# A change to a kernel

A Trainium2 kernel in raw Bass. Each change is traced through the code before it is run; then its result is given, and at the end why.

## The inputs

From the reference program:

~~~python
kernel_name = 'mk_gnn_ffn_d1_gnn_r32_57d9bd'
~~~

The reference program's inputs, by name, type and shape:

~~~text
x: float32 [3125, 256]
src: int32 [53125]
dst: int32 [53125]
edge_type_16: int32 [53125]
edge_weight1: float32 [53125, 1]
L0_gnn_weight: float32 [16, 256, 256]
L0_ffn_Wr: float32 [256, 8]
L0_ffn_br: float32 [8]
L0_ffn_W1: float32 [8, 256, 512]
L0_ffn_b1: float32 [8, 512]
L0_ffn_W2: float32 [8, 512, 256]
L0_ffn_b2: float32 [8, 256]
L0_ffn_gamma: float32 [256]
L0_ffn_beta: float32 [256]
~~~

## The kernel

This version passes the check below. Parts that the changes do not touch are left out, as marked.

~~~python
import numpy as np
import concourse.bass as bass
from concourse import mybir
from contextlib import ExitStack
F32 = mybir.dt.float32
F32R = mybir.dt.float32r
I32 = mybir.dt.int32
U32 = mybir.dt.uint32
ALU = mybir.AluOpType
ACT = mybir.ActivationFunctionType
AX = mybir.AxisListType
P = 128
N_NODES, D = 3125, 256
N_RELS = 16
N_EDGES = 53125
N_EXPERTS, D_FF, TOP_K = 8, 512, 2
LN_EPS = 1e-5
CAPACITY = float(-(-N_NODES * 5 // (4 * N_EXPERTS)))
KH = D // P
OFF = P // 2
NT = -(-(N_NODES + OFF) // P)
LAST = N_NODES + OFF - (NT - 1) * P
CHUNK = 512
NCH = -(-N_EDGES // CHUNK)
CT = CHUNK // P
TAIL = N_EDGES - (NCH - 1) * CHUNK
NO_NODE = 1 << 19
N_TILES = NCH * CT
GT = 3
NGR = -(-N_TILES // GT)
WINS = (11, 15, 17)
PLACE = (0, 5, 11)
# ... lines 33 to 35 left out
RN = 3 * P
RW = RN + GN
FRONT = 32
# ... lines 39 to 43 left out
def last_node(g):
    return min(PACE * g + drift(g) + GN - 1, N_NODES - 1 + GN)
# ... lines 46 to 67 stand in the diff
NF = D_FF // P
NQ = TOP_K * NF
NU = NQ // 2
ACOLS = NG * TG
KEYS = P * N_RELS
NEWTON = 11
assert NT % 2 == 1 and NG == 13
# ... lines 75 to 80 stand in the diff
        base = [16512]
        def region(nbytes):
            at = base[0]
            base[0] = at + -(-nbytes // 32) * 32
            assert base[0] <= nc.sbuf_usable_end, base[0]
            return at
        def at(name, shape, dtype, offset):
            return nc.alloc_sbuf_tensor_at(name, shape, dtype, offset=offset)
        def sb(name, shape, dtype=F32):
# ... lines 90 to 110 stand in the diff
        mean_sum = sb("mean_sum", [P, KH, NT])
        mean = sb("mean", [P, KH])
        rt = sb("rt", [1, 16, N_EXPERTS])
        warm = sb("warm", [1, 2])
# ... lines 115 to 122 left out
        stat2 = sb("stat2", [P, 2, 6])
        mv2 = sb("mv2", [P, 2, 2])
# ... lines 125 to 128 left out
        y2 = sb("y2", [P, 2])
# ... lines 130 to 144 left out
        fl_col = sb("fl_col", [P, 2])
        norm_flat = norm_col[:].rearrange("p c j -> p (c j)")
        idx_flat = idx_col[:].rearrange("p c j -> p (c j)")
# ... lines 148 to 155 stand in the diff
        src_rows = at("src_rows", [NCH, CHUNK], I32, r_rows)
        rel_rows = at("rel_rows", [NCH, CHUNK], I32, r_rows + 2048)
# ... lines 158 to 168 left out
        agg = ring[:, FRONT:FRONT + KH * N_RELS * RW].rearrange("p (h r n) -> p h r n", h=KH, r=N_RELS)
# ... lines 170 to 178 left out
        fb_agg = at("fb_agg", [P, KH, N_RELS, P], F32, r_agg)
# ... lines 180 to 185 left out
        fb_zero = at("fb_zero", [P, P], F32, r_agg + 47104)
        fb_idx = at("fb_idx", [P, CT], I32, r_agg + 47616)
        fb_stat = at("fb_stat", [P, 6], F32, r_agg + 47648)
# ... lines 189 to 194 stand in the diff
        lo = at("lo", [P, 2 * GT, D], F32R, r_edge + 18432)
        sel = at("sel", [P, 2, GT, WK], F32R, r_edge + 24576)
        w1_all = at("w1_all", [P, N_EXPERTS, KH, D_FF], F32, r_edge)
        z = at("z", [P, 2, 2, D], F32, r_edge)
        o = at("o", [P, 2, 2, D], F32, r_edge + 4096)
        ps = ctx.enter_context(nc.psum_tensor("ps", [P, 8, 512], F32))
        bank = [ps[:, i, :] for i in range(8)]
# ... lines 202 to 208 stand in the diff
        stat1_ready, mv1_ready, rstd1_ready, nb1_ready, xn_ready = (
            sem("stat1_ready"), sem("mv1_ready"), sem("rstd1_ready"), sem("nb1_ready"), sem("xn_ready"))
        xn_stored = sem("xn_stored")
        floats_ready, meta_tp, idx_ready_sem, meta_copied, dve_meta = (
            sem("floats_ready"), sem("meta_tp"), sem("idx_copied"), sem("meta_copied"), sem("dve_meta"))
        dst_ready, w0_ps, flag_cols, places_ready, keys_ready, flag_ready = (
# ... lines 215 to 218 left out
        summed, carried, evacuated, crossed = sem("summed"), sem("carried"), sem("evacuated"), sem("crossed")
        transformed = sem("transformed")
        x1_ready, stat2_ready, mv2_ready, root_ready, rec_ready, m_ready, y_ready = (
            sem("x1_ready"), sem("stat2_ready"), sem("mv2_ready"), sem("root_ready"), sem("rec_ready"),
            sem("m_ready"), sem("y_ready"))
        xl_ready, xl_tp, xlt_ready = sem("xl_ready"), sem("xl_tp"), sem("xlt_ready")
        fb_const, fb_step, fb_gathered = sem("fb_const"), sem("fb_step"), [sem(f"fb_gathered{k}") for k in range(CT)]
        fb_split_hi, fb_split_lo, fb_sel_ready, fb_summed = (
            sem("fb_split_hi"), sem("fb_split_lo"), sem("fb_sel_ready"), sem("fb_summed"))
        fb_evac, fb_transformed, fb_x, fb_ln, fb_xl, fb_tp, fb_xlt, fb_keys, fb_kept, fb_closed = (
            sem("fb_evac"), sem("fb_transformed"), sem("fb_x"), sem("fb_ln"), sem("fb_xl"), sem("fb_tp"),
            sem("fb_xlt"), sem("fb_keys"), sem("fb_kept"), sem("fb_closed"))
        mean_ready, logits_ready, route, exp_done = sem("mean_ready"), sem("logits_ready"), sem("route"), sem("exp_done")
        idx_ready = sem("idx_ready")
        w1_in_sem = sem("w1_in")
# ... lines 234 to 248 left out
        full = LAST // 16 * 16
        def tiles_of(g):
            return range(GT * g, min(GT * g + GT, N_TILES))
        def sums(g):
# ... lines 253 to 258 stand in the diff
        def flat(a):
            return a.rearrange("(c e) -> c e", e=CHUNK)
        def rows_in(t0, t1):
            return x_in[t0 * P - OFF:t1 * P - OFF, :].rearrange("(t p) d -> p t d", p=P)
        @block.sync
        def _(sp):
            for b, (t0, t1) in enumerate(XBLOCKS):
                if b == 0:
                    sp.dma_start(x[OFF:P, 0, :], x_in[0:P - OFF, :]).then_inc(x_in_sem[0], 16)
                first, end = max(t0, 1), min(t1, NT - 1)
# ... lines 269 to 271 left out
            sp.dma_start(x[full:LAST, NT - 1, :], x_in[N_NODES - LAST + full:N_NODES, :]).then_inc(x_in_sem[-1], 16)
            for b, (t0, t1) in enumerate(XBLOCKS):
                sp.wait_ge(xn_ready, t1)
                if b == 0:
# ... lines 276 to 298 stand in the diff
                sp.dma_start(w2_raw[:, k * NF:(k + 1) * NF, :], w2_in.rearrange("e (j p) d -> e p j d", p=P)[e]
                             ).then_inc(w2_got[k], 16)
                sp.dma_start(b2_pair[0:1, k, :], b2_in[bass.ds(e, 1), :]).then_inc(b2_got, 16)
            def store_out(gi, b):
                sp.wait_ge(o_ready, gi + 1)
                sp.dma_start(out[bass.ds(gi * TG - OFF, TG), :].rearrange("(s p) d -> p s d", p=P),
                             o[:, b, :, :]).then_inc(out_written[b], 16)
# ... lines 306 to 316 stand in the diff
            sp.dma_start(out[N_NODES - LAST + full:N_NODES, :], o[full:LAST, 0, 0, :]).then_inc(out_written[0], 16)
            sp.wait_ge(out_written[0], 16 * (NG // 2) + 48)
            sp.wait_ge(out_written[1], 16 * (NG // 2))
        @block.gpsimd
        def _(pool):
# ... lines 322 to 330 left out
            nc.gpsimd.memset(norm_rows[cut:NCH, :], 0.0).then_inc(rows_filled, 1)
# ... lines 332 to 337 stand in the diff
            nc.gpsimd.affine_select(out=ident[:], in_=ident[:], compare_op=ALU.not_equal, fill=1.0, base=0,
                                    pattern=[[-1, P]], channel_multiplier=1).then_inc(ident_ready, 1)
            nc.gpsimd.memset(ones[:], 1.0)
# ... lines 341 to 361 left out
            general = pool.value_load(flag[0:1, 0:1], min_val=0, max_val=1)
# ... lines 363 to 369 stand in the diff
                nc.gpsimd.tensor_copy(fb_iota[:], fb_int[:]).then_inc(fb_const, 1)
                with pool.Fori(0, NT) as t:
                    with pool.Fori(0, NCH) as c:
# ... lines 373 to 384 left out
                pool.wait_ge(fb_xlt, KH * NT + KH)
            def rstd_pool(var, out_ap, n, half, ready, step_at, count=1):
# ... lines 387 to 402 stand in the diff
            nc.gpsimd.tensor_copy(xs_hi[:, 0, :, :], acc[:, :, 0:TG]).then_inc(xshi_ready, 1)
            nc.gpsimd.tensor_copy(xs_hi[:, 1, :, :], acc[:, :, TG:2 * TG]).then_inc(xshi_ready, 1)
            for k in range(TOP_K):
                pool.wait_ge(w2hi_ready, k + 1)
                half = slice(k * NF, k * NF + NF)
                nc.gpsimd.tensor_tensor(w2_lo[:, half, :], w2_raw[:, half, :], w2_hi[:, half, :].bitcast(F32),
                                        ALU.subtract).then_inc(w2lo_ready, 1)
# ... lines 410 to 416 stand in the diff
                    pool.wait_ge(ffn1_done, gi * NU + NU)
# ... lines 418 to 426 stand in the diff
            step(2, 0)
            with pool.Fori(1, 5) as i:
# ... lines 429 to 433 left out
        def _(act):
# ... lines 435 to 441 stand in the diff
                nc.scalar.dma_start(rows[cut:end, :], flat(src[cut * CHUNK:end * CHUNK])).then_inc(here, 16)
                nc.scalar.dma_start(rows[end:NCH, 0:TAIL], src[end * CHUNK:N_EDGES].unsqueeze(0)).then_inc(here, 16)
# ... lines 444 to 476 left out
            def evacuate(gr):
                n = GN_LAST if gr == NGR - 1 else GN
                window = sums(gr)[:, :, 0:n * N_RELS].rearrange("p h (n r) -> p h r n", r=N_RELS)
# ... lines 480 to 490 stand in the diff
                                     ).then_inc(root_ready, 1)
            def keep(t):
                act.wait_ge(xl_tp, t + 1)
                for h in range(KH):
                    nc.scalar.activation(acc[:, h, t * P:(t + 1) * P], bank[6][:, h * P:(h + 1) * P], ACT.Copy,
                                         accum_out=mean_sum[:, h, t:t + 1]).then_inc(xlt_ready, 1)
            for gr in range(NGR):
# ... lines 498 to 500 left out
                for t in range(NT):
                    if gr == DONE_AT[t] + 3:
# ... lines 503 to 508 stand in the diff
                for t in range(NT):
# ... lines 510 to 517 stand in the diff
                    nc.scalar.activation(warm[:, 0:1], ident[0:1, 0:1], ACT.Exp)
                if DONE_AT[t] + 6 >= NGR:
                    keep(t)
            act.wait_ge(flag_ready, 1)
            general = act.value_load(flag[0:1, 0:1], min_val=0, max_val=1)
            with act.If(general):
                with act.Fori(0, NT) as t:
                    with act.Fori(0, NCH) as c:
                        for k in range(CT):
# ... lines 527 to 529 left out
                            nc.scalar.activation(fb_hi[:], fb_gath[:, k, :], ACT.Copy,
                                                 scale=norm_col[:, bass.ds(c, 1), k]).then_inc(fb_split_hi, 1)
                    act.wait_ge(fb_closed, t + 1)
                    for b in range(8):
                        cols = slice(b % 4 * 32, b % 4 * 32 + 32)
# ... lines 535 to 543 stand in the diff
                                             accum_out=mean_sum[:, h, bass.ds(t, 1)]).then_inc(fb_xlt, 1)
            act.wait_ge(route, 2)
            nc.scalar.activation(rt[:, 2, :], rt[:, 0, :], ACT.Exp, bias=rt[:, 1, 0:1], accum_out=rt[:, 3, 0:1]
# ... lines 547 to 594 left out
        def _(dve):
# ... lines 596 to 732 left out
            def carry(gr):
                at0 = dve.value_load(place0[0:1, gr:gr + 1], min_val=0, max_val=RN - 1)
                dve.wait_ge(summed, gr + 1)
                dve.wait_ge(evacuated, gr)
# ... lines 737 to 753 stand in the diff
                V.bn_aggr(mv2[:, t % 2, :], stat2[:, t % 2, :]).then_inc(mv2_ready, 1)
# ... lines 755 to 764 left out
            def refined(t):
                b = slice(t % 2, t % 2 + 1)
                dve.wait_ge(m_ready, t + 1)
                V.scalar_tensor_tensor(out=y2[:, b], in0=m2[:, b], scalar=1.5, in1=rec2[:, b], op0=ALU.add,
                                       op1=ALU.mult).then_inc(y_ready, 1)
# ... lines 770 to 776 stand in the diff
                choose(gr)
# ... lines 778 to 796 left out
                for t in range(NT):
                    if gr == DONE_AT[t] + 2:
                        add_messages(t)
                    if gr == DONE_AT[t] + 3:
# ... lines 801 to 806 stand in the diff
                    if gr == DONE_AT[t] + 3:
# ... lines 808 to 814 stand in the diff
                if DONE_AT[t] + 3 >= NGR:
# ... lines 816 to 818 left out
                    refine(t)
                if DONE_AT[t] + 4 >= NGR:
                    refined(t)
                    normalise(t)
            def reciprocal_root(t, var, ve, y, m):
                n = [0]
                def then(ins):
                    n[0] += 1
# ... lines 827 to 834 left out
                assert n[0] == NEWTON
            dve.wait_ge(flag_ready, 1)
# ... lines 837 to 844 stand in the diff
                    with dve.Fori(0, NCH) as c:
                        for k in range(CT):
# ... lines 847 to 851 left out
                            V.scalar_tensor_tensor(out=fb_lo[:], in0=fb_gath[:, k, :], scalar=norm_col[:, bass.ds(c, 1), k],
                                                   in1=fb_hi[:].bitcast(F32), op0=ALU.mult, op1=ALU.subtract
                                                   ).then_inc(fb_split_lo, 1)
# ... lines 855 to 861 stand in the diff
                    nop_waits(dve)
                    V.bn_stats(fb_stat[:], tile).then_inc(fb_ln, 1)
                    dve.wait_ge(fb_ln, t * (NEWTON + 3) + 2)
# ... lines 865 to 871 stand in the diff
                dve.wait_ge(fb_xlt, KH * NT + KH)
# ... lines 873 to 929 left out
            def residual(gi, b, n):
                if not isinstance(gi, int) or gi >= 2:
                    dve.wait_ge(o_ready, gi - 1)
                dve.wait_ge(xlb_ready, gi + 1)
# ... lines 934 to 940 stand in the diff
                    V.bn_stats(stat[:, s, :], z[:, b, s, :]).then_inc(stat3_ready, 1)
                dve.wait_ge(stat3_ready, gi * 2 + n)
                nop_waits(dve)
                for s in range(n):
                    last = V.bn_aggr(mv3[:, b, s, :], stat[:, s, :])
                last.then_inc(mv3_ready, 1)
            def norm_out(gi, b, n):
                dve.wait_ge(rstd3_ready, gi + 1)
                dve.wait_ge(xb_ready, gi + 1)
                for s in range(n):
                    V.scalar_tensor_tensor(out=z[:, b, s, :], in0=z[:, b, s, :], scalar=mv3[:, b, s, 0:1],
                                           in1=gamma[:], op0=ALU.subtract, op1=ALU.mult).then_inc(zg_ready, 1)
                if not isinstance(gi, int) or gi >= 2:
                    dve.wait_ge(out_written[b], gi * 8 - 8 if b else gi * 8 + 16)
                for s in range(n):
# ... lines 956 to 962 stand in the diff
            for u in range(NU):
                gelu_lo(0, 0, u)
            dve.wait_ge(b2_ps, 1)
            V.tensor_copy(b2c[:], bank[6][:, 0:D]).then_inc(b2_ready, 1)
# ... lines 967 to 988 left out
        def _(pe):
# ... lines 990 to 992 left out
            def split_product(out_ap, a_hi, a_lo, b_hi, b_lo, first, last):
                mm(out_ap, a_lo, b_hi, start=first, stop=False)
                mm(out_ap, a_hi, b_lo, start=False, stop=False)
                return mm(out_ap, a_hi, b_hi, start=False, stop=last)
# ... lines 997 to 1016 left out
            def sum_group(gr):
# ... lines 1018 to 1021 left out
                for i, j in enumerate(tiles):
                    pe.wait_ge(lo_ready, j + 1)
                    first, last = i == 0, i == len(tiles) - 1
                    n = WINS[i] * N_RELS
                    cols = slice(PLACE[i] * N_RELS, PLACE[i] * N_RELS + n)
                    for part in (hi, lo):
                        for h in range(KH):
                            done = mm(sums(gr)[:, h, cols], part[:, j % (2 * GT), h * P:(h + 1) * P],
# ... lines 1030 to 1065 stand in the diff
                if gr == 2:
                    pe.wait_ge(consts_in, 48)
# ... lines 1068 to 1075 stand in the diff
            pe.wait_ge(flag_ready, 1)
            general = pe.value_load(flag[0:1, 0:1], min_val=0, max_val=1)
            with pe.If(general):
                pe.wait_ge(fb_const, 2)
                pe.wait_ge(xlt_ready, KH * NT + KH)
                with pe.Fori(0, NT) as t:
# ... lines 1082 to 1084 left out
                    with pe.Fori(0, NCH) as c:
                        for k in range(CT):
# ... lines 1087 to 1089 left out
                            for part in (fb_hi, fb_lo):
                                for b in range(8):
                                    h = b // 4
                                    last = mm(bank[b], part[:, h * P:(h + 1) * P], fb_sel[:, b % 4 * 512:b % 4 * 512 + 512],
                                              start=False, stop=False)
                            last.then_inc(fb_summed, 1)
                    for b in range(8):
# ... lines 1097 to 1105 stand in the diff
                        last = nc.tensor.transpose(bank[1][:, h * P:(h + 1) * P],
                                                   fb_row[:, h * P:(h + 1) * P], ident[:])
                    last.then_inc(fb_tp, 1)
            pe.wait_ge(mean_ready, 1)
            pe.wait_ge(b1t_ready, 1)
            for h in range(KH):
                last = mm(bank[5][0:1, 0:N_EXPERTS], mean[:, h:h + 1], wr[:, h, :], start=h == 0, stop=h == KH - 1)
# ... lines 1113 to 1115 left out
            def ffn1(gi, b):
                pe.wait_ge(xslo_ready, gi + 1)
                for u in range(NU):
# ... lines 1119 to 1121 left out
                    for v in range(2):
                        k, f = divmod(2 * u + v, NF)
                        for kh in range(KH):
                            cols = slice(f * P, (f + 1) * P)
# ... lines 1126 to 1157 left out
def build(nc, shapes):
    args = [nc.dram_tensor(f"in_{n}_dram", s, d, kind="ExternalInput").ap() for n, (s, d) in shapes.items()]
    args.append(nc.dram_tensor("out_0_dram", (N_NODES, D), F32, kind="ExternalOutput").ap())
# ... lines 1161 to 1169 left out
~~~

## The check

Each version is built for the chip and then run in the instruction-level simulator with its race detector on. The run must end, and the outputs must be finite and agree with the reference within bounds. A version can fail by a data race, a semaphore race, a deadlock, NaN or inf, wrong values, a read of memory that it has not written, or a refusal by the build. The simulator fills memory that was never written with NaN and refuses most reads of bytes that still belong to an earlier tile.

## Change 1, to the kernel above

~~~diff
--- before.py
+++ after.py
@@ -46,22 +46,22 @@
 GROUPS_FOR = [min([g for g in range(1, NGR) if first_node(g) + OFF >= P * (t + 1)] + [NGR]) for t in range(NT)]
 TILES_BEFORE = [max(0, int(last_node(g) + OFF - RN) // P + 1) if last_node(g) + OFF >= RN else 0 for g in range(NGR)]
 CROSSES = [int(PACE * g + drift(g) + GN + OFF) // RN > int(max(0, first_node(g)) + OFF) // RN for g in range(NGR)]
-UNITS = N_RELS * KH
-PER_GROUP = 6
+CHUNKS = ((0, 3), (3, 6), (6, 9), (9, 12), (12, 16))
+NC = len(CHUNKS)
+MOST = max(b - a for a, b in CHUNKS)
+N_CHUNKS = NT * NC
 def plan():
     at, out = 0, []
     for g in range(NGR):
-        start = at
-        while at < NT * UNITS and at - start < PER_GROUP and GROUPS_FOR[at // UNITS] < g + (at < UNITS):
-            at += 1
-        out.append((start, at))
-    out.append((at, NT * UNITS))
-    return out
-PLAN = plan()
+        ready = at < N_CHUNKS and GROUPS_FOR[at // NC] < g
+        out.append(at if ready else None)
+        at += ready
+    return out, at
+CHUNK_WITH, N_INSIDE = plan()
 FIRST_CHECK = 20
 CHECK_TILE = next(t for t in range(NT) if GROUPS_FOR[t] > FIRST_CHECK + 12)
-DONE_AT = [next(g for g in range(NGR + 1) if PLAN[g][1] >= (t + 1) * UNITS) for t in range(NT)]
-assert all(TILES_BEFORE[g] == 0 or DONE_AT[TILES_BEFORE[g] - 1] <= g for g in range(NGR))
+DONE_AT = [CHUNK_WITH.index(t * NC + NC - 1) if t * NC + NC <= N_INSIDE else NGR for t in range(NT)]
+assert all(TILES_BEFORE[g] == 0 or DONE_AT[TILES_BEFORE[g] - 1] <= g + 1 for g in range(NGR))
 XBLOCKS = ((0, 3), (3, 8), (8, 14), (14, 19), (19, 23), (23, NT))
 TG = 2 * P
 NG = -(-NT * P // TG)
@@ -75,6 +75,8 @@
 def gnn_ffn(nc, x_in, src_in, dst_in, rel_in, norm_in, w_in, wr_in, br_in, w1_in, b1_in, w2_in, b2_in,
             gamma_in, beta_in, out):
     xn_d = nc.dram_tensor("xn_d", [NT * P - OFF, D], F32, kind="Internal").ap()
+    x1_d = nc.dram_tensor("x1_d", [NT * P, D], F32, kind="Internal").ap()
+    xl_d = nc.dram_tensor("xl_d", [NT * P, D], F32, kind="Internal").ap()
     xn_tiles = xn_d[P - OFF:, :].rearrange("(t p) d -> p t d", p=P)
     ctx = ExitStack()
     with ctx:
@@ -90,21 +92,20 @@
             return at(name, shape, dtype, region(4 * int(np.prod(shape[1:]))))
         def sem(name):
             return ctx.enter_context(nc.semaphore(name))
-        x = sb("x", [P, NT, D])
-        acc = sb("acc", [P, KH, ACOLS])
-        r_xl = region(4 * 2 * NG * D)
-        xl = at("xl", [P, 2 * NG, D], F32, r_xl)
-        r_check = r_xl + 4 * 16 * D
+        r_acc = region(4 * KH * ACOLS)
+        acc = at("acc", [P, KH, ACOLS], F32, r_acc)
+        r_check = r_acc + 4 * 12 * P
         w0 = at("w0", [P, NGR], F32, r_check)
         b1_rows = at("b1_rows", [N_EXPERTS * NF, P], F32, r_check + 576)
         fl = at("fl", [P, 2, N_TILES], F32, r_check + 1088)
-        fl_row = at("fl_row", [1, 8, NGR + 1], F32, r_check + 4416)
+        fl_row = at("fl_row", [1, 8, NGR + 1], F32, r_check + 4 * ACOLS)
+        assert 1088 + 4 * 2 * N_TILES <= 4 * 13 * P - 4 * P and 4 * 8 * (NGR + 1) <= 4 * 13 * P - 4 * P
+        xt = sb("xt", [P, 3, D])
+        xl = sb("xl", [P, 2, D])
         ident = sb("ident", [P, P])
         ones = sb("ones", [P, P])
         minus_half = sb("minus_half", [P, 6])
         eps = sb("eps", [P, 6])
-        gamma = sb("gamma", [P, D])
-        beta = sb("beta", [P, D])
         wr = sb("wr", [P, KH, N_EXPERTS])
         b1t = sb("b1t", [P, N_EXPERTS * NF])
         b1s = sb("b1s", [P, NQ])
@@ -148,8 +149,18 @@
         key_flat = key_col[:].rearrange("p c j -> p (c j)")
         r_w = region(32768)
         w = at("w", [P, N_RELS, KH, D], F32, r_w)
+        w_lo = at("w_lo", [P, N_RELS, KH, D], F32R, r_w)
         g_hi = at("g_hi", [P, 2, NQ, TG], F32R, r_w)
         g_lo = at("g_lo", [P, 2, NQ, TG], F32R, r_w + 16384)
+        r_whi = region(32768)
+        x = at("x", [P, NT, D], F32, r_whi)
+        w_hi = at("w_hi", [P, N_RELS, KH, D], F32R, r_whi)
+        gamma = at("gamma", [P, D], F32, r_whi)
+        beta = at("beta", [P, D], F32, r_whi + 1024)
+        x1_g = at("x1_g", [P, 2, 2, D], F32, r_whi + 2048)
+        xl_g = at("xl_g", [P, 2, 2, D], F32, r_whi + 6144)
+        sum_hi = sb("sum_hi", [P, 2, KH, MOST, P], F32R)
+        sum_lo = sb("sum_lo", [P, 2, KH, MOST, P], F32R)
         r_agg = region(53248)
         xn = at("xn", [P, NT, D], F32, r_agg)
         r_rows = r_agg + 4 * NT * D
@@ -189,6 +200,7 @@
         fb_mv = at("fb_mv", [P, 2], F32, r_agg + 47680)
         fb_row = at("fb_row", [P, D], F32, r_agg + 48128)
         fb_root = at("fb_root", [P, 3], F32, r_agg + 47712)
+        fb_xt = at("fb_xt", [P, D], F32, r_agg + 49152)
         r_edge = region(32768)
         gath = at("gath", [P, 4 * GT, D], F32, r_edge)
         hi = at("hi", [P, 2 * GT, D], F32R, r_edge + 12288)
@@ -202,7 +214,16 @@
         win_flat = bank[7][:, 0:N_TILES]
         x_in_sem = [sem(f"x_in{b}") for b in range(len(XBLOCKS))]
         src_here, dst_here, rel_here, norm_here = sem("src_here"), sem("dst_here"), sem("rel_here"), sem("norm_here")
-        consts_in, bc_in, w_here = sem("consts_in"), sem("bc_in"), sem("w_here")
+        consts_in, bc_in = sem("consts_in"), sem("bc_in")
+        w_here = [sem(f"w_here{c}") for c in range(NC)]
+        whi_ready, wlo_ready = sem("whi_ready"), sem("wlo_ready")
+        sumhi_ready, sumlo_ready, chunk_done = sem("sumhi_ready"), sem("sumlo_ready"), sem("chunk_done")
+        xt_here = [sem(f"xt_here{b}") for b in range(3)]
+        x1_stored = [sem(f"x1_stored{b}") for b in range(3)]
+        xl_stored = [sem(f"xl_stored{b}") for b in range(2)]
+        xt_zeroed = sem("xt_zeroed")
+        group_in = [sem("group_in0"), sem("group_in1")]
+        fb_loaded, fb_stored = sem("fb_loaded"), sem("fb_stored")
         x_zeroed, rows_filled, ident_ready = sem("x_zeroed"), sem("rows_filled"), sem("ident_ready")
         ring_zeroed = sem("ring_zeroed")
         pool_step, consts_ready = sem("pool_step"), sem("consts_ready")
@@ -253,6 +274,8 @@
             return ps[:, 2 * (g % 2):2 * (g % 2) + 2, :]
         def rows_of(t):
             return LAST if t == NT - 1 else P
+        def xt_of(t):
+            return 2 if t == NT - 1 else t % 2
         block = ctx.enter_context(nc.Block())
         def nop_waits(engine):
             engine.nop(nofuse=True)
@@ -276,23 +299,68 @@
                     sp.dma_start(xn_d[0:P - OFF, :], xn[OFF:P, 0, :]).then_inc(xn_stored, 16)
                 first = max(t0, 1)
                 sp.dma_start(xn_tiles[:, first - 1:t1 - 1, :], xn[:, first:t1, :]).then_inc(xn_stored, 16)
-            for r in range(N_RELS):
-                sp.dma_start(w[:, r, :, :], w_in[r].rearrange("(h p) o -> p h o", p=P)).then_inc(w_here, 16)
+            for c, (r0, r1) in enumerate(CHUNKS):
+                sp.dma_start(w[:, r0:r1, :, :], w_in[r0:r1].rearrange("r (h p) o -> p r h o", p=P)
+                             ).then_inc(w_here[c], 16)
             sp.dma_start(b1_rows[:], b1_in.rearrange("e (j p) -> (e j) p", p=P)).then_inc(consts_in, 16)
             sp.dma_start(wr[:], wr_in.rearrange("(h p) e -> p h e", p=P)).then_inc(consts_in, 16)
             sp.dma_start(br[:], br_in.unsqueeze(0)).then_inc(consts_in, 16)
-            sp.dma_start(gamma[:], gamma_in.unsqueeze(0).to_broadcast([P, D])).then_inc(bc_in, 16)
-            sp.dma_start(beta[:], beta_in.unsqueeze(0).to_broadcast([P, D])).then_inc(bc_in, 16)
-            sp.wait_ge(summed, NGR)
-            for e in range(N_EXPERTS):
-                sp.dma_start(w1_all[:, e, :, :], w1_in[e].rearrange("(h p) f -> p h f", p=P)).then_inc(w1_in_sem, 16)
+            sp.wait_ge(xt_zeroed, 2)
+            sp.dma_start(xt[OFF:P, 0, :], x_in[0:P - OFF, :]).then_inc(xt_here[0], 16)
+            sp.dma_start(xt[:, 1, :], x_in[P - OFF:2 * P - OFF, :]).then_inc(xt_here[1], 16)
+            sp.dma_start(xt[0:full, 2, :], x_in[N_NODES - LAST:N_NODES - LAST + full, :]).then_inc(xt_here[2], 16)
+            sp.dma_start(xt[full:LAST, 2, :], x_in[N_NODES - LAST + full:N_NODES, :]).then_inc(xt_here[2], 16)
+            def load_w1():
+                sp.wait_ge(summed, NGR)
+                for e in range(N_EXPERTS):
+                    sp.dma_start(w1_all[:, e, :, :], w1_in[e].rearrange("(h p) f -> p h f", p=P)).then_inc(w1_in_sem, 16)
+            late = next(t for t in range(NT) if DONE_AT[t] + 4 >= NGR)
+            for t in range(NT):
+                b = xt_of(t)
+                sp.wait_ge(x1_ready, t + 1)
+                sp.dma_start(x1_d[t * P:(t + 1) * P, :], xt[:, b, :]).then_inc(x1_stored[b], 16)
+                if t == late:
+                    load_w1()
+                sp.wait_ge(xl_ready, t + 1)
+                sp.dma_start(xl_d[t * P:(t + 1) * P, :], xl[:, t % 2, :]).then_inc(xl_stored[t % 2], 16)
+                if t + 2 < NT - 1:
+                    sp.wait_ge(x1_stored[b], 16 * (t // 2) + 16)
+                    sp.dma_start(xt[:, b, :], x_in[(t + 2) * P - OFF:(t + 3) * P - OFF, :]).then_inc(xt_here[b], 16)
+            sp.wait_ge(x1_stored[0], 16 * (NT // 2))
+            sp.wait_ge(x1_stored[1], 16 * (NT // 2))
+            sp.wait_ge(x1_stored[2], 16)
+            sp.wait_ge(xl_stored[0], 16 * (NT // 2) + 16)
+            sp.wait_ge(xl_stored[1], 16 * (NT // 2))
             sp.wait_ge(flag_ready, 1)
             general = sp.value_load(flag[0:1, 0:1], min_val=0, max_val=1)
             with sp.If(general):
-                sp.wait_ge(xl_ready, NT)
-                sp.dma_start(x[OFF:P, 0, :], x_in[0:P - OFF, :]).then_inc(fb_x, 16)
-                sp.dma_start(x[:, 1:NT - 1, :], rows_in(1, NT - 1)).then_inc(fb_x, 16)
-                sp.dma_start(x[0:LAST, NT - 1, :], x_in[N_NODES - LAST:N_NODES, :]).then_inc(fb_x, 16)
+                sp.wait_ge(transformed, NT)
+                sp.wait_ge(fb_const, 1)
+                for t in range(NT):
+                    r0, r1 = (OFF if t == 0 else 0), rows_of(t)
+                    first = t * P - OFF + r0
+                    sp.dma_start(fb_xt[r0:r1, :], x_in[first:first + r1 - r0, :]).then_inc(fb_loaded, 16)
+                    sp.wait_ge(fb_loaded, 16 * t + 16)
+                    sp.dma_start(x1_d[t * P:t * P + r1, :], fb_xt[0:r1, :]).then_inc(fb_stored, 16)
+                    sp.wait_ge(fb_stored, 16 * t + 16)
+                with sp.Fori(0, NT) as t:
+                    sp.wait_ge(fb_stored, t * 32 + 16 * NT)
+                    sp.dma_start(fb_xt[:], x1_d[bass.ds(t * P, P), :]).then_inc(fb_x, 16)
+                    sp.wait_ge(fb_xl, t + 1)
+                    sp.dma_start(x1_d[bass.ds(t * P, P), :], fb_xt[:]).then_inc(fb_stored, 16)
+                    sp.dma_start(xl_d[bass.ds(t * P, P), :], fb_row[:]).then_inc(fb_stored, 16)
+                sp.wait_ge(fb_stored, 48 * NT)
+                sp.wait_ge(fb_xlt, KH * NT + KH)
+            def load_group(gi, b, n):
+                rows = bass.ds(gi * TG, n * P)
+                for tile, rows_d in ((xl_g, xl_d), (x1_g, x1_d)):
+                    sp.dma_start(tile[:, b, 0:n, :], rows_d[rows, :].rearrange("(s p) d -> p s d", p=P)
+                                 ).then_inc(group_in[b], 16)
+            sp.wait_ge(transformed, NT)
+            load_group(0, 0, 2)
+            sp.dma_start(gamma[:], gamma_in.unsqueeze(0).to_broadcast([P, D])).then_inc(bc_in, 16)
+            sp.dma_start(beta[:], beta_in.unsqueeze(0).to_broadcast([P, D])).then_inc(bc_in, 16)
+            load_group(1, 1, 2)
             sp.wait_ge(idx_ready, 1)
             for k in range(TOP_K):
                 e = sp.value_load(top_i[0:1, k:k + 1], min_val=0, max_val=N_EXPERTS - 1)
@@ -306,11 +374,15 @@
             sp.wait_ge(o_ready, 1)
             sp.dma_start(out[0:P - OFF, :], o[OFF:P, 0, 0, :]).then_inc(out_written[0], 16)
             sp.dma_start(out[P - OFF:TG - OFF, :], o[:, 0, 1, :]).then_inc(out_written[0], 16)
+            load_group(2, 0, 2)
             store_out(1, 1)
+            load_group(3, 1, 2)
             with sp.Fori(1, NG // 2 - 1) as i:
                 for b in range(2):
                     store_out(2 * i + b, b)
+                    load_group(2 * i + b + 2, b, 2)
             store_out(NG - 3, 0)
+            load_group(NG - 1, 0, 1)
             store_out(NG - 2, 1)
             sp.wait_ge(o_ready, NG)
             sp.dma_start(out[N_NODES - LAST:N_NODES - LAST + full, :], o[0:full, 0, 0, :]).then_inc(out_written[0], 16)
@@ -332,6 +404,8 @@
             pool.wait_ge(rows_filled, 4)
             nc.gpsimd.memset(x[0:OFF, 0, :], 0.0).then_inc(x_zeroed, 1)
             nc.gpsimd.memset(x[:, NT - 1, :], 0.0).then_inc(x_zeroed, 1)
+            nc.gpsimd.memset(xt[0:OFF, 0, :], 0.0).then_inc(xt_zeroed, 1)
+            nc.gpsimd.memset(xt[:, 2, :], 0.0).then_inc(xt_zeroed, 1)
             nc.gpsimd.memset(eps[:], LN_EPS)
             nc.gpsimd.memset(minus_half[:], -0.5)
             after(nc.gpsimd.memset(ident[:], 0.0))
@@ -363,7 +437,7 @@
             with pool.If(general):
                 pool.wait_ge(transformed, NT)
                 pool.wait_ge(xl_ready, NT)
-                nc.gpsimd.memset(x[0:OFF, 0, :], 0.0).then_inc(x_zeroed, 1)
+                nc.gpsimd.memset(fb_xt[0:OFF, :], 0.0)
                 nc.gpsimd.memset(fb_zero[:], 0.0)
                 nc.gpsimd.iota(fb_int[:], [[1, KEYS]], base=0, channel_multiplier=0).then_inc(fb_const, 1)
                 pool.wait_ge(fb_const, 1)
@@ -387,16 +461,17 @@
                 nc.gpsimd.tensor_tensor(var_eps[:, 0:n], var, eps[:, 0:n], ALU.add).then_inc(pool_step, 1)
                 pool.wait_ge(pool_step, step_at)
                 nc.gpsimd.tensor_tensor(out_ap, var_eps[:, 0:n], half, ALU.pow).then_inc(ready, count)
-            def add_b2(gi, n):
-                cols = xl[:, bass.ds(gi * 2, n), :]
+            def add_b2(gi, b, n):
+                pool.wait_ge(group_in[b], gi * 16 + 16 if b else gi * 16 + 32)
+                cols = xl_g[:, b, 0:n, :]
                 nc.gpsimd.tensor_tensor(cols, cols, b2c[:].unsqueeze(1).to_broadcast([P, n, D]), ALU.add
                                         ).then_inc(xlb_ready, 1)
             def rstd_out(gi, b, n, step_at):
                 pool.wait_ge(mv3_ready, gi + 1)
                 rstd_pool(mv3[:, b, 0:n, 1], rstd3[:, bass.ds(gi * 2, n)], n, minus_half[:, 0:n],
                           rstd3_ready, step_at)
-            def add_beta(gi, n):
-                cols = x[:, bass.ds(gi * 2, n), :]
+            def add_beta(gi, b, n):
+                cols = x1_g[:, b, 0:n, :]
                 nc.gpsimd.tensor_tensor(cols, cols, beta[:].unsqueeze(1).to_broadcast([P, n, D]), ALU.add
                                         ).then_inc(xb_ready, 1)
             pool.wait_ge(xlt_ready, KH * NT + KH)
@@ -410,7 +485,7 @@
             pool.wait_ge(b2_ready, 1)
             pool.wait_ge(bc_in, 32)
             pool.wait_ge(xl_ready, NT)
-            add_b2(0, 2)
+            add_b2(0, 0, 2)
             base_steps = steps[0]
             def step(gi, b):
                 if not isinstance(gi, int) or gi + 2 < NG:
@@ -418,9 +493,9 @@
                     nc.gpsimd.tensor_copy(xs_hi[:, b, :, :], acc[:, :, bass.ds(gi * TG + 2 * TG, TG)]
                                           ).then_inc(xshi_ready, 1)
                 if not isinstance(gi, int) or gi + 1 < NG:
-                    add_b2(gi + 1, 1 if isinstance(gi, int) and gi + 1 == NG - 1 else 2)
+                    add_b2(gi + 1, 1 - b, 1 if isinstance(gi, int) and gi + 1 == NG - 1 else 2)
                 n = 1 if isinstance(gi, int) and gi == NG - 1 else 2
-                add_beta(gi, n)
+                add_beta(gi, b, n)
                 rstd_out(gi, b, n, gi + (base_steps + 1))
             step(0, 0)
             step(1, 1)
@@ -435,7 +510,6 @@
             act.sem_inc(gelu_done, NU)
             act.sem_inc(xlt_ready, KH)
             act.sem_inc(fb_xlt, KH)
-            act.sem_inc(fb_kept, 1)
             cut, end = NCH // 32 * 32, NCH - 1
             def load_rows(rows, src, here):
                 nc.scalar.dma_start(rows[0:cut, :], flat(src[0:cut * CHUNK])).then_inc(here, 16)
@@ -480,11 +554,25 @@
                 at0 = act.value_load(place0[0:1, gr:gr + 1], min_val=0, max_val=RN - 1)
                 act.wait_ge(carried if gr else summed, max(gr, 1))
                 if TILES_BEFORE[gr]:
-                    act.wait_ge(transformed, TILES_BEFORE[gr])
+                    act.wait_ge(sumlo_ready, NC * TILES_BEFORE[gr])
                 if CROSSES[gr]:
                     at1 = act.value_load(place1[0:1, gr:gr + 1], min_val=FRONT - GN, max_val=FRONT - 1)
                     nc.scalar.activation(agg_before[:, :, :, bass.ds(at1, n)], window, ACT.Copy).then_inc(crossed, 1)
                 nc.scalar.activation(agg[:, :, :, bass.ds(at0, n)], window, ACT.Copy).then_inc(evacuated, 1)
+            def weights_hi(c):
+                r0, r1 = CHUNKS[c]
+                act.wait_ge(w_here[c], 16)
+                nc.scalar.activation(w_hi[:, r0:r1, :, :], w[:, r0:r1, :, :], ACT.Copy).then_inc(whi_ready, 1)
+            def sums_hi(i):
+                t, c = divmod(i, NC)
+                r0, r1 = CHUNKS[c]
+                if i >= 2:
+                    act.wait_ge(chunk_done, i - 1)
+                if i == 0:
+                    act.wait_ge(ring_zeroed, 1)
+                col, n = t * P % RN, rows_of(t)
+                nc.scalar.activation(sum_hi[:, i % 2, :, 0:r1 - r0, 0:n], agg[:, :, r0:r1, col:col + n], ACT.Copy
+                                     ).then_inc(sumhi_ready, 1)
             def root(t):
                 act.wait_ge(mv2_ready, t + 1)
                 nc.scalar.activation(root2[:, t % 2:t % 2 + 1], mv2[:, t % 2, 1:2], ACT.Sqrt, bias=eps[:, 0:1]
@@ -503,6 +591,10 @@
                         root(t)
                 if gr > 1:
                     evacuate(gr - 2)
+                if 1 <= gr <= NC:
+                    weights_hi(gr - 1)
+                if CHUNK_WITH[gr] is not None:
+                    sums_hi(CHUNK_WITH[gr])
                 if gr == 3:
                     act.wait_ge(b1_tp, 1)
                     nc.scalar.activation(b1t[:], bank[6][:, 0:N_EXPERTS * NF], ACT.Copy).then_inc(b1t_ready, 1)
@@ -510,8 +602,12 @@
                     if gr == DONE_AT[t] + 6:
                         keep(t)
             evacuate(NGR - 2)
+            for i in range(N_INSIDE, (NT - 1) * NC):
+                sums_hi(i)
             evacuate(NGR - 1)
             for t in range(NT):
+                for i in range(max(N_INSIDE, (NT - 1) * NC) if t == NT - 1 else N_CHUNKS, N_CHUNKS):
+                    sums_hi(i)
                 if DONE_AT[t] + 3 >= NGR:
                     root(t)
                 if t == NT - 1:
@@ -535,9 +631,6 @@
                         last = nc.scalar.activation(fb_agg[:, b // 4, :, cols],
                                                     bank[b].rearrange("p (n r) -> p r n", r=N_RELS), ACT.Copy)
                     last.then_inc(fb_evac, 1)
-                    act.wait_ge(fb_xl, t + 1)
-                    nc.scalar.activation(xl[:, bass.ds(t, 1), :].rearrange("p a d -> p (a d)"), fb_row[:], ACT.Copy
-                                         ).then_inc(fb_kept, 1)
                     act.wait_ge(fb_tp, t + 1)
                     for h in range(KH):
                         nc.scalar.activation(acc[:, h, bass.ds(t * P, P)], bank[1][:, h * P:(h + 1) * P], ACT.Copy,
@@ -737,17 +830,31 @@
                 node = sums(gr)[:, :, 0:N_RELS]
                 V.tensor_tensor(node, node, agg[:, :, :, bass.ds(at0, 1)].rearrange("p h r n -> p h (r n)"), ALU.add
                                 ).then_inc(carried, 1)
+            def weights_lo(c):
+                r0, r1 = CHUNKS[c]
+                dve.wait_ge(whi_ready, c + 1)
+                V.tensor_tensor(w_lo[:, r0:r1, :, :], w[:, r0:r1, :, :], w_hi[:, r0:r1, :, :].bitcast(F32), ALU.subtract
+                                ).then_inc(wlo_ready, 1)
+            def sums_lo(i):
+                t, c = divmod(i, NC)
+                r0, r1 = CHUNKS[c]
+                dve.wait_ge(sumhi_ready, i + 1)
+                col, n = t * P % RN, rows_of(t)
+                V.tensor_tensor(sum_lo[:, i % 2, :, 0:r1 - r0, 0:n], agg[:, :, r0:r1, col:col + n],
+                                sum_hi[:, i % 2, :, 0:r1 - r0, 0:n].bitcast(F32), ALU.subtract).then_inc(sumlo_ready, 1)
             def add_messages(t):
                 dve.wait_ge(transformed, t + 1)
                 n = rows_of(t)
                 if t == CHECK_TILE:
                     V.tensor_scalar(flag[:, 0:1], bank[4 + t % 2][0:1, 384:385], 0.5, None, ALU.is_gt
                                     ).then_inc(flag_ready, 1)
-                V.tensor_tensor(x[0:n, t, :], x[0:n, t, :], bank[4 + t % 2][0:n, 0:D], ALU.add).then_inc(x1_ready, 1)
+                b = xt_of(t)
+                dve.wait_ge(xt_here[b], 32 if t == NT - 1 else 16 * (t // 2) + 16)
+                V.tensor_tensor(xt[0:n, b, :], xt[0:n, b, :], bank[4 + t % 2][0:n, 0:D], ALU.add).then_inc(x1_ready, 1)
             def spread(t):
                 dve.wait_ge(x1_ready, t + 1)
                 nop_waits(dve)
-                V.bn_stats(stat2[:, t % 2, :], x[:, t, :]).then_inc(stat2_ready, 1)
+                V.bn_stats(stat2[:, t % 2, :], xt[:, xt_of(t), :]).then_inc(stat2_ready, 1)
             def moments(t):
                 dve.wait_ge(stat2_ready, t + 1)
                 nop_waits(dve)
@@ -770,7 +877,10 @@
             def normalise(t):
                 b = slice(t % 2, t % 2 + 1)
                 dve.wait_ge(y_ready, t + 1)
-                V.tensor_scalar(xl[:, t, :], x[:, t, :], mv2[:, t % 2, 0:1], y2[:, b], ALU.subtract, ALU.mult
+                if t >= 2:
+                    dve.wait_ge(xl_stored[t % 2], 16 * (t // 2))
+                    dve.wait_ge(xl_tp, t - 1)
+                V.tensor_scalar(xl[:, t % 2, :], xt[:, xt_of(t), :], mv2[:, t % 2, 0:1], y2[:, b], ALU.subtract, ALU.mult
                                 ).then_inc(xl_ready, 1)
             dve.wait_ge(consts_ready, 1)
             for gr in range(NGR):
@@ -801,6 +911,10 @@
                         invert(t)
                 if gr > 1:
                     carry(gr - 1)
+                if 1 <= gr <= NC:
+                    weights_lo(gr - 1)
+                if CHUNK_WITH[gr] is not None:
+                    sums_lo(CHUNK_WITH[gr])
                 for t in range(NT):
                     if gr == DONE_AT[t] + 2:
                         spread(t)
@@ -808,7 +922,11 @@
                         refine(t)
                 misses(gr - FIRST_CHECK)
             carry(NGR - 1)
+            for i in range(N_INSIDE, (NT - 1) * NC):
+                sums_lo(i)
             for t in range(NT):
+                for i in range(max(N_INSIDE, (NT - 1) * NC) if t == NT - 1 else N_CHUNKS, N_CHUNKS):
+                    sums_lo(i)
                 if DONE_AT[t] + 2 >= NGR:
                     add_messages(t)
                     spread(t)
@@ -837,8 +955,6 @@
             general = dve.value_load(flag[0:1, 0:1], min_val=0, max_val=1)
             with dve.If(general):
                 dve.wait_ge(fb_const, 2)
-                dve.wait_ge(fb_x, 48)
-                dve.wait_ge(x_zeroed, 3)
                 V.tensor_scalar(key_flat, key_flat, float(OFF * N_RELS), None, ALU.add).then_inc(fb_keys, 1)
                 dve.wait_ge(fb_keys, 1)
                 with dve.Fori(0, NT) as t:
@@ -855,7 +971,8 @@
                     dve.wait_ge(fb_sel_ready, (t + 1) * N_TILES)
                     V.tensor_scalar(key_flat, key_flat, float(-KEYS), None, ALU.add).then_inc(fb_keys, 1)
                     dve.wait_ge(fb_keys, t + 2)
-                    tile = x[:, bass.ds(t, 1), :].rearrange("p a d -> p (a d)")
+                    tile = fb_xt[:]
+                    dve.wait_ge(fb_x, t * 16 + 16)
                     dve.wait_ge(fb_transformed, t + 1)
                     V.tensor_tensor(tile, tile, bank[0][:, 0:D], ALU.add).then_inc(fb_ln, 1)
                     dve.wait_ge(fb_ln, t * (NEWTON + 3) + 1)
@@ -865,7 +982,7 @@
                     nop_waits(dve)
                     V.bn_aggr(fb_mv[:], fb_stat[:]).then_inc(fb_ln, 1)
                     dve.wait_ge(fb_ln, t * (NEWTON + 3) + 3)
-                    dve.wait_ge(fb_kept, t + 1)
+                    dve.wait_ge(fb_xlt, t * KH + KH)
                     y = fb_root[:, 1:2]
                     reciprocal_root(t, fb_mv[:, 1:2], fb_root[:, 0:1], y, fb_root[:, 2:3])
                     V.tensor_scalar(fb_row[:], tile, fb_mv[:, 0:1], y, ALU.subtract, ALU.mult).then_inc(fb_xl, 1)
@@ -934,7 +1051,7 @@
                 for s in range(n):
                     dve.wait_ge(ffn2_done, gi * 2 + (s + 1 + 2))
                     V.tensor_tensor(z[:, b, s, :], bank[4 + s][:, 0:D],
-                                    xl[:, bass.ds(gi * 2 + s, 1), :].rearrange("p a d -> p (a d)"), ALU.add
+                                    xl_g[:, b, s, :], ALU.add
                                     ).then_inc(z_ready, 1)
                 for s in range(n):
                     dve.wait_ge(z_ready, gi * 2 + (s + 1 + 2))
@@ -956,7 +1073,7 @@
                     dve.wait_ge(zg_ready, gi * 2 + (s + 1))
                     last = V.scalar_tensor_tensor(out=o[:, b, s, :], in0=z[:, b, s, :],
                                                   scalar=rstd3[:, bass.ds(gi * 2 + s, 1)],
-                                                  in1=x[:, bass.ds(gi * 2 + s, 1), :].rearrange("p a d -> p (a d)"),
+                                                  in1=x1_g[:, b, s, :],
                                                   op0=ALU.mult, op1=ALU.add)
                 last.then_inc(o_ready, 1)
             dve.wait_ge(bc_in, 32)
@@ -1030,36 +1147,38 @@
                                       sel[:, gr % 2, i, 0:n], start=first and part is hi, stop=last and part is lo,
                                       skip_group_check=True)
                 done.then_inc(summed, 1)
-            def transform(units):
-                for u in range(*units):
-                    t, k = divmod(u, UNITS)
-                    if k == 0:
-                        pe.wait_ge(evacuated, GROUPS_FOR[t])
-                        if t >= 2:
-                            pe.wait_ge(x1_ready, t - 1)
-                    if t == CHECK_TILE and k == 0:
-                        pe.wait_ge(flag_cols, 2)
-                        mm(bank[4 + t % 2][0:1, 384:385], fl_col[:, 0:1], ones[:, 0:1], start=True, stop=False)
-                        mm(bank[4 + t % 2][0:1, 384:385], fl_col[0:1, 1:2], ones[0:1, 0:1], start=False, stop=True)
-                    if t == 0 and k == 0:
-                        pe.wait_ge(w_here, 16 * N_RELS)
-                        pe.wait_ge(ring_zeroed, 1)
-                    r, h = divmod(k, KH)
-                    col = t * P % RN
-                    n = rows_of(t)
-                    done = mm(bank[4 + t % 2][0:n, 0:D], agg[:, h, r, col:col + n], w[:, r, h, :], start=k == 0,
-                              stop=k == UNITS - 1)
-                    if k == UNITS - 1:
-                        done.then_inc(transformed, 1)
+            def transform(i):
+                t, c = divmod(i, NC)
+                r0, r1 = CHUNKS[c]
+                b, n = 4 + t % 2, rows_of(t)
+                if c == 0 and t >= 2:
+                    pe.wait_ge(x1_ready, t - 1)
+                if c == 0 and t == CHECK_TILE:
+                    pe.wait_ge(flag_cols, 2)
+                    mm(bank[b][0:1, 384:385], fl_col[:, 0:1], ones[:, 0:1], start=True, stop=False)
+                    mm(bank[b][0:1, 384:385], fl_col[0:1, 1:2], ones[0:1, 0:1], start=False, stop=True)
+                if t == 0:
+                    pe.wait_ge(wlo_ready, c + 1)
+                pe.wait_ge(sumlo_ready, i + 1)
+                for r in range(r0, r1):
+                    for h in range(KH):
+                        done = split_product(bank[b][0:n, 0:D], sum_hi[:, i % 2, h, r - r0, 0:n],
+                                             sum_lo[:, i % 2, h, r - r0, 0:n], w_hi[:, r, h, :], w_lo[:, r, h, :],
+                                             r == 0 and h == 0, r == N_RELS - 1 and h == KH - 1)
+                done.then_inc(chunk_done, 1)
+                if c == NC - 1:
+                    pe.wait_ge(chunk_done, i + 1)
+                    pe.sem_inc(transformed, 1)
             def xl_tile(t):
                 pe.wait_ge(xl_ready, t + 1)
                 pe.wait_ge(xlt_ready, t * KH + KH)
                 for h in range(KH):
-                    last = nc.tensor.transpose(bank[6][:, h * P:(h + 1) * P], xl[:, t, h * P:(h + 1) * P], ident[:])
+                    last = nc.tensor.transpose(bank[6][:, h * P:(h + 1) * P], xl[:, t % 2, h * P:(h + 1) * P], ident[:])
                 last.then_inc(xl_tp, 1)
             for gr in range(NGR):
                 sum_group(gr)
-                transform(PLAN[gr])
+                if CHUNK_WITH[gr] is not None:
+                    transform(CHUNK_WITH[gr])
                 for t in range(NT):
                     if gr == DONE_AT[t] + 4:
                         xl_tile(t)
@@ -1068,8 +1187,8 @@
                     nc.tensor.transpose(bank[6][:, 0:N_EXPERTS * NF], b1_rows[:],
                                         ident[0:N_EXPERTS * NF, 0:N_EXPERTS * NF]).then_inc(b1_tp, 1)
             for t in range(NT):
-                if DONE_AT[t] == NGR:
-                    transform((max(PLAN[NGR][0], t * UNITS), (t + 1) * UNITS))
+                for i in range(max(N_INSIDE, t * NC), (t + 1) * NC):
+                    transform(i)
                 if t > 0 and DONE_AT[t - 1] + 4 >= NGR:
                     xl_tile(t - 1)
             xl_tile(NT - 1)
@@ -1097,9 +1216,12 @@
                         last = mm(bank[b], fb_zero[:], fb_iota[:, 0:512], start=False, stop=True)
                     last.then_inc(fb_closed, 1)
                     pe.wait_ge(fb_evac, t + 1)
-                    for u in range(UNITS):
-                        r, h = divmod(u, KH)
-                        last = mm(bank[0][:, 0:D], fb_agg[:, h, r, :], w[:, r, h, :], start=u == 0, stop=u == UNITS - 1)
+                    for r in range(N_RELS):
+                        for h in range(KH):
+                            for part in (w_lo, w_hi):
+                                last = mm(bank[0][:, 0:D], fb_agg[:, h, r, :], part[:, r, h, :].bitcast(F32),
+                                          start=r == 0 and h == 0 and part is w_lo,
+                                          stop=r == N_RELS - 1 and h == KH - 1 and part is w_hi)
                     last.then_inc(fb_transformed, 1)
                     pe.wait_ge(fb_xl, t + 1)
                     for h in range(KH):
~~~

### Trace

1. The hunks, in order.
- Plan: 32 units per tile become 5 chunks. `CHUNK_WITH[g]` holds at most one chunk index per group.
- DRAM scratch: `x1_d` and `xl_d` are added.
- SBUF: the resident `x` and `xl` give way to `xt` (3 slots) and `xl` (2 slots). The check buffers move inside `acc`. `w_lo` aliases `w`. `x`, `w_hi`, `gamma`, `beta`, `x1_g` and `xl_g` share `r_whi`. `sum_hi`, `sum_lo` and `fb_xt` are new.
- Semaphores: `w_here[c]`, `whi_ready`, `wlo_ready`, `sumhi_ready`, `sumlo_ready`, `chunk_done`, `xt_here`, `x1_stored`, `xl_stored`, `xt_zeroed`, `group_in`, `fb_loaded`, `fb_stored`.
- Sync: chunked weight loads, a store/reload loop per tile, and group loads.
- GpSimd: zeroing of `xt`, and `add_b2`/`add_beta` on staged groups.
- ScalarE: `weights_hi`, `sums_hi`. VectorE: `weights_lo`, `sums_lo`, and `xt`/`xl` slots. TensorE: `transform(i)` with split products in banks 4 and 5, and the wait on `evacuated` removed.

2. Space. NT = 25, NCH = 104, N_TILES = 416, NGR = 139, ACOLS = 3328, MOST = 4. Old bytes: `x` 25600, `acc` 26624, `xl` 26624, `gamma`+`beta` 2048, total 80896. New bytes: 26624 + 3072 + 2048 + 32768 + 8192 + 8192 = 80896. The totals are identical, so the region assert still holds. `fb_xt` ends at 50176, inside 53248.

3. Do the check buffers in `acc` die in time? `w0`, `b1_rows` and `fl` cover columns 1536 to 2640 of half 0. `fl_row` covers 1536 to 2656 of half 1. The first `keep` there is t = 12, well after CHECK_TILE, which is tile 5 or 6. TensorE waits `flag_cols` before that tile's chunk 0, and `keep(12)` follows through `xl_tp`. Readers in left-out lines cannot be listed, but the old home was overwritten from tile 16, so none lasts for all groups.

4. Is `x` dead before `w_hi` is written over it? Sync waits `xn_ready` up to NT before it issues the weight loads. `weights_hi(c)` waits `w_here[c]` at 16, so every `x` read behind `xn_ready` precedes it. `weights_lo` waits `whi_ready` and subtracts in place at equal addresses. TensorE waits `wlo_ready` c+1 in tile 0. Closed.

5. `sum_hi`/`sum_lo` slots. `sums_hi(i)` for i = 2 waits `chunk_done` at 1, so chunk 0 has been read by TensorE, which itself waited `sumlo_ready` 1. VectorE writes `sum_lo` slot 0 only after `sumhi_ready` 3. A middle i = 60 waits 59, and the last, i = 124, waits 123. Both slots are protected. `transformed` is incremented after `pe.wait_ge(chunk_done, i + 1)`, so it means completion.

6. Could the loops deadlock? In iteration gr, ScalarE runs `evacuate(gr - 2)`, then `sums_hi`. VectorE runs `carry(gr - 1)`, then `sums_lo`. TensorE runs `sum_group(gr)`, then `transform`. `evacuate(g)` runs in iteration g+2 and needs `sumlo_ready` for tiles whose DONE_AT is at most g+1, by the assert. No cycle appears. `load_w1` blocks sync on `summed` NGR only at a tile whose `normalise` is after the loop, so no in-loop work depends on the delayed store.

7. `xt` and `xl` recycling. Tile 0 uses slot 0, tile 1 slot 1, tile 24 slot 2. `xt_here[0]` for t = 2 needs 32: the first load plus the reload issued after `x1_stored[0]` 16 and `xl_ready` 1. Tile 23 is reloaded at t = 21, and t = 22 reloads nothing. Final counts: `x1_stored[0]` 12 stores = 192, `xl_stored[0]` 13 stores = 208, as waited. `normalise(t)` waits both the store of t-2 and `xl_tp` t-1. Closed.

8. Group staging. `group_in[0]` must be 32 at gi = 0 and 64 at gi = 2. `group_in[1]` must be 32 at gi = 1. The formulas `gi*16+32` and `gi*16+16` give these. Each reload follows a wait on `o_ready` for the group that used the slot, group 12 included. Loads start after `transformed` NT, so `w_hi` is no longer read on the normal path.

9. Who orders the ring `agg` for its new reader on ScalarE? The writer is `nc.scalar.activation(agg[:, :, :, bass.ds(at0, n)], window, ACT.Copy).then_inc(evacuated, 1)`. The new reader is `nc.scalar.activation(sum_hi[...], agg[:, :, r0:r1, col:col + n], ACT.Copy)`. Its only waits are `chunk_done` i-1 and, for i = 0, `ring_zeroed`. No wait on `evacuated` stands in `sums_hi` or between the two calls.

10. Do the two touch the same bytes? `plan` admits tile t when GROUPS_FOR[t] < g. A tile takes about 128/22.5 = 5.7 groups and has 5 chunks, so in general a tile's chunk 0 falls at g = GROUPS_FOR[t] + 1. There ScalarE has just issued `evacuate(g - 2)`, which is group GROUPS_FOR[t] - 1. By the minimum in GROUPS_FOR, that group still begins below column P(t+1), so its window covers columns of tile t. The read of `sum_hi` chunk 0 includes them.

11. Is there a detour that orders them? `evacuate(g-2)` waits `carried` g-2, and `carry(g-2)` on VectorE waited `evacuated` g-2. That covers groups up to g-3 only. `chunk_done` i-1 belongs to a chunk of an earlier iteration, so it does not cover group g-2 either. VectorE's `carry(g-1)` does wait `evacuated` g-1, but it orders VectorE, not ScalarE. Later chunks of the tile are covered through the next `evacuate`. Chunk 0 is not.

12. The tail has no wait on `evacuated` in `sums_hi` either. `evacuate(NGR - 1)` produces increment 139, and `sums_hi(120)` reads tile 24. `carry(NGR-1)` waits only 138, and the removed TensorE wait `evacuated, GROUPS_FOR[t]` was the one that reached 139 in the printed lines.

13. Does queue order on ScalarE suffice? The Trainium skill's VectorE page warns that a following same-engine instruction without a semaphore can read stale data, names a ScalarE accumulator read back as a `scale` operand, and says the compiler treats a same-engine read-after-write as needing a semaphore. Strict FIFO issue on ScalarE is not completion. The kernel agrees elsewhere: `spread` waits `x1_ready`, `moments` waits `stat2_ready`, and GpSimd waits its own `fb_const`. The suspicion stands.

14. The fallback branch: `fb_xt` is loaded after `fb_const` 1 and consumed after `fb_x`. `fb_row` is rewritten after `fb_xlt`, but its DMA to `xl_d` is awaited by sync only at the next trip (`fb_stored` t*32+16*NT), and the next `fb_x` load follows that wait. VectorE waits that `fb_x`, so this closes.

15. Weighing. Values, space, counts and slot reuse hold up. The fault met first is the unordered ScalarE write of `agg` by `evacuate` followed by the ScalarE read in `sums_hi`, at the first tile's chunk 0 or the next tiles'. It is present on every schedule. What remains uncertain is whether the detector counts ScalarE's queue order as enough. The forecast is a data race on the ring.

Verdict before the run: it fails with a data race (chance of passing: 32 in 100).

### Result

The version failed with a data race.

~~~text
RaceCondition: Single-core race (core 0)
READ(ring_120) without proper synchronization with prior op WRITE(ring_120) which is Activation instruction #798, but this READ is only synchronized with Activation instructions through #792.
Prior Instruction I-6571 : ACT Activation out=[dt.float32@ring_120_set:R[Activation_tmp_6569][[13216, 128], [412, 32], [1, 28]]] in=[dt.float32@ps_set+1024:[[4096, 128], [512, 2], [1, 16], [16, 28]], 0, 1, 0] func=ActivationFunctionType.Copy  update:S[evacuated]++1
Current Instruction I-6573 : ACT Activation wait:S[chunk_done]>=114 out=[dt.float32r@sum_hi_107_set+1024:[[2048, 128], [512, 2], [1, 384]]] in=[dt.float32@ring_120_set+288:[[13216, 128], [6592, 2], [412, 3], [1, 128]], 0, 1, 0] func=ActivationFunctionType.Copy  update:S[sumhi_ready]++1
~~~

## Trying a fix

Steps 9 to 12 found it: I-6571 is the `evacuate` write, #798. I-6573, waiting `chunk_done` 114, is `sums_hi(115)`, tile 23 chunk 0 at 32 + 256 = 288, synchronized only through #792. Separately, `keep(23)` precedes `sums_hi(120)`, while TensorE puts `transform(120)` before `xl_tile(23)`: a cycle.

~~~diff
--- before.py
+++ after.py
@@ -567,4 +567,6 @@
                 t, c = divmod(i, NC)
                 r0, r1 = CHUNKS[c]
+                if c == 0:
+                    act.wait_ge(evacuated, GROUPS_FOR[t])
                 if i >= 2:
                     act.wait_ge(chunk_done, i - 1)
@@ -1188,7 +1190,9 @@
                                         ident[0:N_EXPERTS * NF, 0:N_EXPERTS * NF]).then_inc(b1_tp, 1)
             for t in range(NT):
+                if t == NT - 1:
+                    xl_tile(t - 1)
                 for i in range(max(N_INSIDE, t * NC), (t + 1) * NC):
                     transform(i)
-                if t > 0 and DONE_AT[t - 1] + 4 >= NGR:
+                if 0 < t < NT - 1 and DONE_AT[t - 1] + 4 >= NGR:
                     xl_tile(t - 1)
             xl_tile(NT - 1)
~~~

The wait covers every evacuation the tile needs; `plan` gives GROUPS_FOR[t] at most gr - 1, already issued, and tile 24 follows all 139. VectorE inherits the order through `sumhi_ready`. In the tail, `xl_tile(23)` now needs only `normalise(23)` and `keep(22)`, both ahead of tile 24's sums, so `keep(23)` can finish. Space is unchanged. Left-out lines or another fault hidden behind the race remain the risk. Chance of passing: 77 in 100.

The patched version passed the check.

The run confirms that the version as patched passes the check; the patched version was not run on a chip. The wait cures the race. It gives up only the overlap of a tile's chunk 0 with the ring copies it needs. The second fault, the cycle at `keep(23)`, rests on the printed loops: no run showed it or tested the TensorE hunk alone, so that hunk is not proven by a run. It puts `xl_tile(23)` ahead of tile 24's transforms.

## Why change 1 failed

The deciding rule is the message's: on ScalarE, an earlier write on the same engine must be proven complete. The Trainium skill's VectorE page agrees, reporting stale same-engine reads without a semaphore. Before the change TensorE read `agg` behind `pe.wait_ge(evacuated, GROUPS_FOR[t])`, which the change deleted. Harm to this copy is unclear: chunk 0 reads relations 0 to 2, while the write ends with relations 3 to 15 of the second half.

The trace in hindsight. The forecast was right. Steps 9 to 11 decided it.

Step 15 is false in "at the first tile's chunk 0 or the next tiles'": the reported pair is i = 115, tile 23. Step 10 is too strong in "so its window covers columns of tile t": `GROUPS_FOR` uses `first_node`, while the write goes to the loaded `at0`. Likely the loaded places missed the read columns in earlier tiles.

Step 12 names the same missing wait at `sums_hi(120)`, but `keep(23)` ahead of it waits `xl_tp` 24, behind `xlt_ready` 48 from `keep(22)`, which follows `evacuate(NGR - 1)`: no unordered read is there. The run stopped before that chunk, and the patched version adds the wait, because 120 has c == 0 and waits for 139. The result settles step 15's doubt: ScalarE queue order does not satisfy the detector.

Step 6's "No cycle appears" is false for the printed code as a whole: the step looks at the loop over the groups and, of the tail, only at `load_w1`. By the printed tail loops ScalarE and TensorE order `keep(23)` and tile 24's chunks in opposite ways; no run reached that point without the patch.

To carry over. When a read moves from one engine to the engine that wrote the buffer, and the old reader's semaphore wait is deleted, check that the new read is still ordered after the write's completion, by its own wait, by an explicit drain or by a chain of waits through another engine, even when the two instructions are neighbours on one queue.
